# Two transformer layers: Nyström and windowed attention with routed expert feed-forward

A Trainium2 kernel in raw Bass, and a series of changes to it. Each change is traced through the code, then its result is given.

The residual `x` stays in SBUF as 16 tiles of 128 tokens, and six blocks (three expert feed-forwards in two weight sets, a Nyström attention, a windowed attention and a last feed-forward) update it in place. In each expert loop SP loads weights into two `wbuf` buffers, PE writes gate, up and down products into alternating PSUM banks, ScalarE applies Silu, and DVE multiplies and accumulates into `x`; one pass of `body` covers two experts over four groups of 512 tokens. The Nyström block runs six Newton steps on `A` and `y` for each batch element, with PE forming products, ScalarE scaling `A` and DVE combining them. `skew` interleaves the stages of a software pipeline, and after the opening `nc.all_engine_barrier()` the order between engines comes from `Track` semaphores: `mark` increments it on an instruction and `need` makes an engine wait for a count.

## The inputs

The reference program's inputs, by name, type and shape:

~~~text
L0_attn_x: float32 [4, 512, 128]
L0_attn_w_qkv: float32 [128, 384]
L0_attn_w_proj: float32 [128, 128]
L0_ffn_Wg: float32 [8, 128, 128]
L0_ffn_Wu: float32 [8, 128, 128]
L0_ffn_Wd: float32 [8, 128, 128]
L0_ffn_Wr: float32 [128, 8]
L0_ffn_temperature: float32 [1]
L1_attn_Wq: float32 [128, 128]
L1_attn_bq: float32 [128]
L1_attn_Wk: float32 [128, 128]
L1_attn_bk: float32 [128]
L1_attn_Wv: float32 [128, 128]
L1_attn_bv: float32 [128]
L1_attn_Wo: float32 [128, 128]
L1_attn_bo: float32 [128]
L1_ffn_router_w: float32 [32, 128]
L1_ffn_router_bias: float32 [32]
L1_ffn_gate_w: float32 [32, 128, 128]
L1_ffn_up_w: float32 [32, 128, 128]
L1_ffn_down_w: float32 [32, 128, 128]
L1_ffn_sgate_w: float32 [512, 128]
L1_ffn_sup_w: float32 [512, 128]
L1_ffn_sdown_w: float32 [128, 512]
~~~

## The kernel

This version passes the check below.

~~~python
import math
from contextlib import ExitStack, contextmanager
import numpy as np
import concourse.bass as bass
from concourse import mybir
F32 = mybir.dt.float32
U32 = mybir.dt.uint32
ALU = mybir.AluOpType
ACT = mybir.ActivationFunctionType
AX = mybir.AxisListType.X
P = 128
class Track:
    def __init__(self, sem, step=1):
        self.sem, self.step = sem, step
        self.base, self.local, self.per_iter, self.i = 0, 0, None, None
    def now(self):
        if self.i is None:
            return self.sem, self.base + self.local
        return self.sem, self.i * self.per_iter + (self.base + self.local)
    def mark(self, instruction):
        instruction.then_inc(self.sem, self.step)
        self.local += self.step
        return self.now()
def need(engine, *values):
    for sem, value in values:
        if sem is not None and not (isinstance(value, int) and value <= 0):
            engine.wait_ge(sem, value)
def skew(n, *stages):
    for t in range(n + len(stages) - 1):
        for k, stage in enumerate(stages):
            if 0 <= t - k < n:
                stage(t - k)
@contextmanager
def loop(nc, count, marks):
    with nc.Fori(0, count) as i:
        for t, n in marks.items():
            t.base, t.local, t.per_iter, t.i = t.base + t.local, 0, n * t.step, i
        yield i
        wrong = {t.sem.name: t.local // t.step for t, n in marks.items() if t.local != n * t.step}
        assert not wrong, f"marks per iteration: {wrong}"
        for t in marks:
            t.base, t.local, t.i = t.base + count * t.per_iter, 0, None
def build(nc, a, out):
    B, S, D = a["x"].shape
    T = B * S
    NT = T // P
    TB = S // P
    GW = 4 * P
    NG = T // GW
    PE, DVE, SCL, POOL, SP = nc.tensor, nc.vector, nc.scalar, nc.gpsimd, nc.sync
    with ExitStack() as ctx:
        tracks = {}
        def sb(name, shape, dt=F32):
            return ctx.enter_context(nc.sbuf_tensor(name, shape, dt))
        def track(name, step=1):
            if name not in tracks:
                tracks[name] = Track(ctx.enter_context(nc.semaphore(name)), step)
            return tracks[name]
        for name in LOOP_TRACKS:
            t = track(name, 16 if "load" in name else 1)
            SP.sem_inc(t.sem, t.step)
            t.local = t.step
        nc.all_engine_barrier()
        bank = [ctx.enter_context(nc.psum_tensor(f"bank{n}", [P, 512], F32)) for n in range(8)]
        x = sb("x", [P, NT, D])
        xn = sb("xn", [P, NT, D])
        xnT = sb("xnT", [P, T])
        ident = sb("ident", [P, P])
        ident2 = sb("ident2", [P, 64])
        headmask = sb("headmask", [P, 16])
        blockones = sb("blockones", [P, P])
        iota_e = sb("iota_e", [P, 32])
        stats = sb("stats", [P, NT, 6])
        mv = sb("mv", [P, NT, 2])
        rstd = sb("rstd", [P, NT])
        s_x = track("x_loaded", 16)
        s_w = track("small_loaded", 16)
        s_c = track("const_pool")
        s_cv = track("const_dve")
        xr = a["x"].rearrange("b (t p) d -> p (b t) d", p=P)
        s_x.mark(SP.dma_start(x[:, :, :], xr))
        def load(name, shape, src):
            t = sb(name, shape)
            s_w.mark(SCL.dma_start(t[:], src))
            return t
        Wr0 = load("Wr0", [D, 8], a["Wr"])
        temp = load("temp", [P, 1], a["temp"].rearrange("(o a) -> o a", o=1).broadcast_to([P, 1]))
        wqkv = load("wqkv", [D, 3 * D], a["wqkv"])
        wproj = load("wproj", [D, D], a["wproj"])
        Wr1 = load("Wr1", [D, 32], a["WrT"])
        rbias = load("rbias", [P, 32], a["rbias"].rearrange("(o a) -> o a", o=1).broadcast_to([P, 32]))
        wq1, wk1, wv1, wo1 = (load(n, [D, D], a[n]) for n in ("Wq", "Wk", "Wv", "Wo"))
        bq1, bk1 = (load(n, [D, 1], a[n].rearrange("(d o) -> d o", o=1)) for n in ("bq", "bk"))
        bv1, bo1 = (load(n, [P, D], a[n].rearrange("(o d) -> o d", o=1).broadcast_to([P, D])) for n in ("bv", "bo"))
        s_c.mark(POOL.memset(ident[:, :], 0.0))
        s_c.mark(POOL.memset(ident2[:, :], 0.0))
        s_c.mark(POOL.memset(headmask[:, :], 1.0))
        s_c.mark(POOL.iota(iota_e[:, :], pattern=[[1, 32]], base=0, channel_multiplier=0,
                           allow_small_or_imprecise_dtypes=True))
        need(POOL, s_c.now())
        s_c.mark(POOL.affine_select(out=ident[:, :], in_=ident[:, :], compare_op=ALU.not_equal, fill=1.0,
                                    base=0, pattern=[[-1, P]], channel_multiplier=1))
        for base in (0, -64):
            s_c.mark(POOL.affine_select(out=ident2[:, :], in_=ident2[:, :], compare_op=ALU.not_equal, fill=1.0,
                                        base=base, pattern=[[-1, 64]], channel_multiplier=1))
            need(POOL, s_c.now())
        s_c.mark(POOL.affine_select(out=headmask[:, :], in_=headmask[:, :], compare_op=ALU.is_ge, fill=0.0,
                                    base=0, pattern=[[-8, 16]], channel_multiplier=1))
        need(POOL, s_c.now())
        s_c.mark(POOL.affine_select(out=headmask[:, :], in_=headmask[:, :], compare_op=ALU.is_ge, fill=0.0,
                                    base=7, pattern=[[8, 16]], channel_multiplier=-1))
        mhalf = sb("mhalf", [P, NT])
        s_c.mark(POOL.memset(mhalf[:, :], -0.5))
        s_cv.mark(DVE.memset(blockones[0:64, 0:64], 1.0))
        s_cv.mark(DVE.memset(blockones[0:64, 64:P], 0.0))
        s_cv.mark(DVE.memset(blockones[64:P, 0:64], 0.0))
        s_cv.mark(DVE.memset(blockones[64:P, 64:P], 1.0))
        need(DVE, s_w.now())
        s_cv.mark(DVE.reciprocal(temp[:, 0:1], temp[:, 0:1]))
        for e in (PE, SCL, DVE):
            need(e, s_c.now(), s_cv.now(), s_w.now(), s_x.now())
        need(POOL, s_cv.now(), s_w.now(), s_x.now())
        s_res = track("x_updated")
        s_ln = {n: track(f"ln_{n}") for n in ("stats", "pow", "norm", "transposed", "evacuated")}
        def layernorm_T(updated, banks=(bank[6], bank[7])):
            done, pow_at = [None] * NG, [None] * NG
            def statistics(g):
                ts = range(4 * g, 4 * g + 4)
                need(DVE, updated[g])
                for t in ts:
                    v = s_ln["stats"].mark(DVE.bn_stats(out=stats[:, t, :], in_=x[:, t, :]))
                need(DVE, v)
                for t in ts:
                    v = s_ln["stats"].mark(DVE.bn_aggr(out=mv[:, t, :], in_=stats[:, t, :]))
                need(DVE, v)
                r = rstd[:, 4 * g:4 * g + 4]
                need(POOL, s_ln["stats"].mark(DVE.tensor_scalar(r, mv[:, 4 * g:4 * g + 4, 1], 1e-5, None, ALU.add)))
                pow_at[g] = s_ln["pow"].mark(POOL.tensor_tensor(r, r, mhalf[:, 4 * g:4 * g + 4], ALU.pow))
            def normalise(g):
                need(DVE, pow_at[g])
                if g == 0:
                    need(DVE, s_ln["transposed"].now())
                for t in range(4 * g, 4 * g + 4):
                    v = s_ln["norm"].mark(DVE.tensor_scalar(xn[:, t, :], x[:, t, :], mv[:, t, 0:1], rstd[:, t:t + 1],
                                                            ALU.subtract, ALU.mult))
                b = banks[g % 2]
                need(PE, v, updated[g], done[g - 2] if g > 1 else (None, 0))
                for t in range(4 * g, 4 * g + 4):
                    last = PE.transpose(b[:, t % 4 * P:(t % 4 + 1) * P], xn[:, t, :], ident[:, :])
                need(SCL, s_ln["transposed"].mark(last))
                done[g] = s_ln["evacuated"].mark(SCL.copy(xnT[:, g * GW:(g + 1) * GW], b[:, :]))
            skew(NG, statistics, normalise)
            return done
        wbuf = [sb(f"wbuf{p}", [P, 3, P]) for p in range(2)]
        sg = [sb(f"sg{p}", [P, GW]) for p in range(2)]
        hT = [sb(f"hT{p}", [P, GW]) for p in range(2)]
        wtab = sb("wtab", [P, NT, 36])
        def expert_loop(E, weights, tag, ready):
            ld = [track(f"expert_load{p}", 16) for p in range(2)]
            gate, up, down = track("expert_gate"), track("expert_up"), track("expert_down")
            silu, hid, acc = track("expert_silu"), track("expert_hidden"), s_res
            psG, psU, psO = bank[0:2], bank[2:4], bank[4:6]
            def load(e, p):
                need(SP, down.now())
                ld[p].mark(SP.dma_start(wbuf[p][:, :, :], weights[bass.ds(e, 1), :, :, :]
                                        .rearrange("o p k n -> p (o k) n")))
            def gate_up(p, g, q, gate_free, up_free, hid_loaded):
                cols = slice(g * GW, (g + 1) * GW)
                need(PE, gate_free, hid_loaded)
                gate.mark(PE.matmul(psG[q][:, :], wbuf[p][:, 0, :], xnT[:, cols], start=True, stop=True))
                need(PE, up_free)
                up.mark(PE.matmul(psU[q][:, :], wbuf[p][:, 1, :], xnT[:, cols], start=True, stop=True))
            def finish(e, p, g, q, gate_at, up_at, sg_free, hT_free, acc_before):
                need(SCL, gate_at, sg_free)
                s = silu.mark(SCL.activation(sg[q][:, :], psG[q][:, :], ACT.Silu))
                need(DVE, s, up_at, hT_free)
                h = hid.mark(DVE.tensor_tensor(hT[q][:, :], sg[q][:, :], psU[q][:, :], ALU.mult))
                need(PE, h, acc_before)
                for j in range(4):
                    last = PE.matmul(psO[q][:, j * P:(j + 1) * P], hT[q][:, j * P:(j + 1) * P],
                                     wbuf[p][:, 2, :], start=True, stop=True)
                d = down.mark(last)
                return d
            def add(e, g, q, d):
                need(DVE, d)
                for j in range(4):
                    t = 4 * g + j
                    last = DVE.scalar_tensor_tensor(out=x[:, t, :], in0=psO[q][:, j * P:(j + 1) * P],
                                                    scalar=wtab[:, t, bass.ds(e, 1)], in1=x[:, t, :],
                                                    op0=ALU.mult, op1=ALU.add)
                return acc.mark(last)
            load(0, 0)
            load(1, 1)
            need(PE, ready)
            need(DVE, *([ready]))
            gate_up(0, 0, 0, (None, 0), (None, 0), ld[0].now())
            def body(i, last_pair):
                G = [gate.now()]
                U = [up.now()]
                SI, HI, AC = [silu.now()], [hid.now()], [acc.now()]
                DN = [down.now()]
                loaded1 = ld[1].now()
                for s in range(8):
                    p, g, q = s // 4, s % 4, s % 2
                    e = i * 2 + p
                    last_step = last_pair and s == 7
                    if not last_step:
                        n = s + 1
                        if n == 4:
                            hl = loaded1
                        elif n == 8:
                            hl = ld[0].now()
                        else:
                            hl = (None, 0)
                        gate_up(0 if n in range(4) or n == 8 else 1, n % 4, n % 2, SI[-1], HI[-1], hl)
                        G.append(gate.now())
                        U.append(up.now())
                    d = finish(e, p, g, q, G[s], U[s], HI[-2] if len(HI) > 1 else HI[0],
                               DN[-2] if len(DN) > 1 else DN[0], AC[max(s - 1, 0)])
                    SI.append(silu.now())
                    HI.append(hid.now())
                    DN.append(d)
                    if s:
                        AC.append(add(*pending))
                    pending = (e, g, q, d)
                    if s == 7:
                        AC.append(add(*pending))
                    if s in (3, 7) and not last_pair:
                        load(i * 2 + 2 + p, p)
                return AC[-NG:]
            with loop(nc, E // 2 - 1, {gate: 8, up: 8, down: 8, silu: 8, hid: 8, acc: 8, ld[0]: 1, ld[1]: 1}) as i:
                body(i, False)
            return body(E // 2 - 1, True)
        r = {n: sb(f"r_{n}", [P, NT, 32]) for n in ("a", "b", "c", "d")}
        top = sb("top", [P, NT, 8])
        topi = sb("topi", [P, NT, 8], U32)
        topf = sb("topf", [P, NT, 8])
        red = {n: sb(f"red_{n}", [P, NT]) for n in ("a", "b", "c", "d")}
        def chained(tr, engine, instruction):
            v = tr.mark(instruction)
            need(engine, v)
            return v
        def logits(W, E, xT_at, tag):
            pe = track("route_logits")
            need(PE, *xT_at)
            for t in range(NT):
                last = PE.matmul(bank[2][:, t * E:(t + 1) * E], xnT[:, t * P:(t + 1) * P], W[:, :],
                                 start=True, stop=True)
            return pe.mark(last)
        def bcast(ap2, n):
            return ap2.unsqueeze(2).broadcast_to([P, NT, n])
        def top_mask(tr, scores, E, k, mask, tmp):
            for t in range(NT):
                v = tr.mark(DVE.max(out=top[:, t, :], in_=scores[:, t, 0:E]))
            need(DVE, v)
            for t in range(NT):
                v = tr.mark(DVE.max_index(out=topi[:, t, :], in_max=top[:, t, :], in_values=scores[:, t, 0:E]))
            need(DVE, v)
            chained(tr, DVE, DVE.tensor_copy(topf[:, :, :], topi[:, :, :]))
            io = iota_e[:, 0:E].unsqueeze(1).broadcast_to([P, NT, E])
            for n in range(k):
                dst = mask if n == 0 else tmp
                chained(tr, DVE, DVE.tensor_tensor(dst[:, :, 0:E], io, bcast(topf[:, :, n], E), ALU.is_equal))
                if n:
                    chained(tr, DVE, DVE.tensor_tensor(mask[:, :, 0:E], mask[:, :, 0:E], tmp[:, :, 0:E], ALU.add))
        def ffn0(tag, updated):
            E = 8
            CENTER, LOWER, UPPER = 1.0 / math.e, 0.5 - math.log(4.0 / 3.0), 0.5
            xT = layernorm_T(updated)
            dv, ac = track(f"route_dve"), track(f"route_act")
            lg = logits(Wr0, E, xT, tag)
            z, inh, w, fb = (r[n][:, :, 0:E] for n in "abcd")
            ps = bank[2][:, 0:NT * E].rearrange("p (t e) -> p t e", e=E)
            need(DVE, lg)
            v = dv.mark(DVE.tensor_scalar(z, ps, temp[:, 0:1], None, ALU.mult))
            need(SCL, v)
            v = ac.mark(SCL.activation(z, z, ACT.Exp, scale=-1.0))
            need(DVE, v)
            c = lambda ins: chained(dv, DVE, ins)
            c(DVE.tensor_scalar(z, z, 1.0, None, ALU.add))
            c(DVE.reciprocal(inh, z))
            c(DVE.tensor_scalar(z, inh, CENTER, None, ALU.subtract))
            c(DVE.tensor_scalar(w, z, -1.0, None, ALU.mult))
            v = c(DVE.tensor_tensor(z, z, w, ALU.max))
            need(SCL, v)
            ac.mark(SCL.activation(w, z, ACT.Exp, scale=-10.0))
            v = ac.mark(SCL.activation(fb, z, ACT.Exp, scale=-1.0 / 0.3))
            need(DVE, v)
            c(DVE.tensor_scalar(z, inh, LOWER, None, ALU.is_ge))
            c(DVE.tensor_tensor(w, w, z, ALU.mult))
            c(DVE.tensor_scalar(z, inh, UPPER, None, ALU.is_le))
            c(DVE.tensor_tensor(w, w, z, ALU.mult))
            c(DVE.tensor_reduce(out=red["a"][:, :], in_=w, axis=AX, op=ALU.add))
            c(DVE.tensor_scalar(red["a"][:, :], red["a"][:, :], 1e-8, None, ALU.is_lt))
            c(DVE.tensor_scalar(red["b"][:, :], red["a"][:, :], -1.0, 1.0, ALU.mult, ALU.add))
            top_mask(dv, r["d"], E, 2, r["a"], r["b"])
            c(DVE.tensor_tensor(fb, fb, z, ALU.mult))
            c(DVE.tensor_reduce(out=red["c"][:, :], in_=fb, axis=AX, op=ALU.add))
            c(DVE.tensor_scalar(red["c"][:, :], red["c"][:, :], 1e-8, None, ALU.max))
            c(DVE.reciprocal(red["c"][:, :], red["c"][:, :]))
            c(DVE.tensor_tensor(red["c"][:, :], red["c"][:, :], red["a"][:, :], ALU.mult))
            c(DVE.tensor_tensor(fb, fb, bcast(red["c"][:, :], E), ALU.mult))
            c(DVE.tensor_tensor(w, w, bcast(red["b"][:, :], E), ALU.mult))
            c(DVE.tensor_tensor(w, w, fb, ALU.add))
            c(DVE.tensor_reduce(out=red["c"][:, :], in_=w, axis=AX, op=ALU.add))
            c(DVE.tensor_scalar(red["c"][:, :], red["c"][:, :], 1e-8, None, ALU.max))
            c(DVE.reciprocal(red["c"][:, :], red["c"][:, :]))
            c(DVE.tensor_scalar(red["c"][:, :], red["c"][:, :], 0.5, None, ALU.mult))
            v = c(DVE.tensor_tensor(wtab[:, :, 0:E], w, bcast(red["c"][:, :], E), ALU.mult))
            return expert_loop(E, a["ffn0_w"], tag, v)
        def ffn1(tag, updated):
            E = 32
            xT = layernorm_T(updated)
            dv, ac = track(f"route_dve"), track(f"route_act")
            lg = logits(Wr1, E, xT, tag)
            z, w, sc = (r[n][:, :, :] for n in "abd")
            ps = bank[2][:, 0:NT * E].rearrange("p (t e) -> p t e", e=E)
            need(DVE, lg)
            c = lambda ins: chained(dv, DVE, ins)
            c(DVE.tensor_tensor(z, ps, rbias[:, :].unsqueeze(1).broadcast_to([P, NT, E]), ALU.add))
            c(DVE.tensor_reduce(out=red["a"][:, :], in_=z, axis=AX, op=ALU.max))
            v = c(DVE.tensor_tensor(z, z, bcast(red["a"][:, :], E), ALU.subtract))
            need(SCL, v)
            v = ac.mark(SCL.activation(z, z, ACT.Exp))
            need(DVE, v)
            c(DVE.tensor_reduce(out=red["a"][:, :], in_=z, axis=AX, op=ALU.add))
            c(DVE.reciprocal(red["a"][:, :], red["a"][:, :]))
            c(DVE.tensor_tensor(sc, z, bcast(red["a"][:, :], E), ALU.mult))
            top_mask(dv, r["d"], E, 4, r["a"], r["b"])
            c(DVE.tensor_tensor(sc, sc, z, ALU.mult))
            c(DVE.tensor_reduce(out=red["a"][:, :], in_=sc, axis=AX, op=ALU.add))
            c(DVE.tensor_scalar(red["a"][:, :], red["a"][:, :], 1e-12, None, ALU.max))
            c(DVE.reciprocal(red["a"][:, :], red["a"][:, :]))
            c(DVE.tensor_scalar(red["a"][:, :], red["a"][:, :], 0.5, None, ALU.mult))
            c(DVE.tensor_tensor(wtab[:, :, 0:E], sc, bcast(red["a"][:, :], E), ALU.mult))
            v = c(DVE.memset(wtab[:, :, E:E + 4], 0.5))
            return expert_loop(E + 4, a["ffn1_w"], tag, v)
        H, HD, M = 16, 8, 64
        NK = H // 2
        R = S // M
        qT, kT = sb("qT", [P, T]), sb("kT", [P, T])
        v_sb = sb("v_sb", [P, NT, D])
        klm, qlm = sb("klm", [P, B, M]), sb("qlm", [P, B, M])
        QB, KB = sb("QB", [P, B, H * M]), sb("KB", [P, B, H * M])
        m1 = [sb(f"m1_{p}", [P, NK]) for p in range(2)]
        r1 = sb("r1", [P, NK, 2])
        E3, E3T = sg, hT
        m3, s3 = sb("m3", [P, B, NK]), sb("s3", [P, B, NK])
        m2, s2, rden = sb("m2", [P, NK]), sb("s2", [P, NK]), sb("rden", [P, B, NK])
        K = [sb(f"K{b}", [P, NK, M]) for b in range(B)]
        KT = sb("KT", [P, NK, M])
        E1 = [sb(f"E1_{p}", [P, H * M]) for p in range(2)]
        E1T = [sb(f"E1T_{p}", [P, NK, P]) for p in range(2)]
        TC = M + HD
        A, Q = ([sb(f"{n}{b}", [P, NK, TC]) for b in range(B)] for n in ("A", "Q"))
        y = [A[b][:, :, M:TC] for b in range(B)]
        A_part = [sb(f"A_part{b}", [P, NK, M]) for b in range(B)]
        y_part = [sb(f"y_part{b}", [P, NK, HD]) for b in range(B)]
        WC = 2 * HD + 2
        WB = sb("WB", [P, B, NK, WC])
        sv = [sb(f"sv{p}", [P, D]) for p in range(2)]
        svT = [sb(f"svT{p}", [P, D]) for p in range(2)]
        HALF = [slice(0, 64), slice(64, P)]
        pe, dv, ac, po = track("attn_pe"), track("attn_dve"), track("attn_act"), track("attn_pool")
        newton = [{n: track(f"newton{b}_{n}") for n in ("pe", "dve", "act")} for b in range(B)]
        def V(ins):
            return chained(dv, DVE, ins)
        def m8(ap2):
            return ap2.unsqueeze(2).broadcast_to([P, NK, M])
        def pv(b):
            return b[:, :].rearrange("p (k m) -> p k m", m=M)
        def pairs(ap2):
            return ap2.unsqueeze(1).broadcast_to([P, NK, M])
        def attn0_constants():
            chained(po, POOL, POOL.memset(WB[:, :, :, :], 0.0))
            need(POOL, po.now())
            chained(po, POOL, POOL.memset(WB[0:64, :, :, 2 * HD:2 * HD + 1], 1.0))
            v = chained(po, POOL, POOL.memset(WB[64:P, :, :, 2 * HD + 1:WC], 1.0))
            for e in (DVE, SCL, PE):
                need(e, v)
        def attn0(updated):
            xT = layernorm_T(updated)
            for e in (DVE, SCL, PE, POOL):
                need(e, updated[-1])
            q_at, k_at, v_at, QB_at, KB_at, klm_at, proj = ([None] * B for _ in range(7))
            free = {}
            def project(b):
                cols = slice(b * S, (b + 1) * S)
                bq, bk, bv = bank[3 * (b % 2)], bank[3 * (b % 2) + 1], bank[3 * (b % 2) + 2]
                need(PE, xT[b], *free.get(b - 2, ()))
                pq = pe.mark(PE.matmul(bq[:, :], wqkv[:, 0:D], xnT[:, cols], start=True, stop=True))
                pk = pe.mark(PE.matmul(bk[:, :], wqkv[:, D:2 * D], xnT[:, cols], start=True, stop=True))
                for j in range(TB):
                    t = b * TB + j
                    last = PE.matmul(bv[:, j * P:(j + 1) * P], xnT[:, t * P:(t + 1) * P], wqkv[:, 2 * D:3 * D],
                                     start=True, stop=True)
                pvv = pe.mark(last)
                need(SCL, pq)
                q_at[b] = ac.mark(SCL.mul(qT[:, cols], bq[:, :], HD ** -0.5))
                need(DVE, pk)
                k_at[b] = dv.mark(DVE.tensor_copy(kT[:, cols], bk[:, :]))
                need(SCL, pvv)
                v_at[b] = ac.mark(SCL.copy(v_sb[:, b * TB:(b + 1) * TB, :], bv[:, :].rearrange("p (j d) -> p j d", d=D)))
                free[b] = (q_at[b], k_at[b], v_at[b])
            def landmarks(b):
                cols = slice(b * S, (b + 1) * S)
                need(DVE, q_at[b], k_at[b])
                for src, lm in ((qT, qlm), (kT, klm)):
                    dv.mark(DVE.tensor_reduce(out=lm[:, b, :], in_=src[:, cols].rearrange("p (m r) -> p m r", r=R), axis=AX, op=ALU.add))
                need(DVE, dv.now())
                for lm in (qlm, klm):
                    klm_at[b] = dv.mark(DVE.tensor_scalar(lm[:, b, :], lm[:, b, :], 1.0 / R, None, ALU.mult))
                need(DVE, dv.now())
                need(POOL, dv.now())
                hm = headmask[:, :].unsqueeze(2).broadcast_to([P, H, M])
                for eng, tr, lm, dst, at in ((DVE, dv, qlm, QB, QB_at), (POOL, po, klm, KB, KB_at)):
                    at[b] = chained(tr, eng, eng.tensor_tensor(dst[:, b, :].rearrange("p (h m) -> p h m", m=M),
                                                      lm[:, b, :].unsqueeze(1).broadcast_to([P, H, M]), hm, ALU.mult))
            skew(B, project, landmarks)
            Qp = lambda b, k: QB[:, b, k * 2 * M:(k + 1) * 2 * M]
            e3_at, e3T_free, s_free, t_free, sc_at, tr_at, kv_done = {}, {}, {}, {}, {}, {}, {}
            bankK, bank2 = bank[4], bank[5]
            fronts = (q_at[-1], k_at[-1], v_at[-1])
            def scores3(i):
                b, k = divmod(i, NK)
                need(PE, QB_at[b], k_at[b], s_free.get(i - 2, fronts[0]), fronts[1], fronts[2])
                sc_at[i] = pe.mark(PE.matmul(bank[i % 2][:, :], Qp(b, k), kT[:, b * S:(b + 1) * S], start=True, stop=True))
                need(DVE, sc_at[i])
                v = dv.mark(DVE.tensor_reduce(out=m3[:, b, k:k + 1], in_=bank[i % 2][:, :], axis=AX, op=ALU.max, negate=True))
                need(SCL, v, tr_at.get(i - 2, (None, 0)))
                e3_at[i] = s_free[i] = ac.mark(SCL.activation(E3[i % 2][:, :], bank[i % 2][:, :], ACT.Exp,
                                                              bias=m3[:, b, k:k + 1], accum_out=s3[:, b, k:k + 1]))
            def transpose3(i):
                b, k = divmod(i, NK)
                bt = bank[2 + i % 2]
                need(PE, e3_at[i], t_free.get(i - 2, (None, 0)))
                for j in range(TB):
                    last = PE.transpose(bt[:, j * P:(j + 1) * P], E3[i % 2][:, j * P:(j + 1) * P], ident[:, :])
                tr_at[i] = pe.mark(last)
                eng, tr = ((SCL, ac), (DVE, dv))[i % 2]
                need(eng, tr_at[i], kv_done.get(i - 2, (None, 0)))
                cp = SCL.copy(E3T[i % 2][:, :], bt[:, :]) if eng is SCL else DVE.tensor_copy(E3T[i % 2][:, :], bt[:, :])
                t_free[i] = tr.mark(cp)
            def values3(i):
                b, k = divmod(i, NK)
                need(PE, t_free[i])
                for j in range(TB):
                    last = PE.matmul(bankK[:, (b * NK + k) * 16:(b * NK + k + 1) * 16], E3T[i % 2][:, j * P:(j + 1) * P],
                                     v_sb[:, b * TB + j, k * 16:(k + 1) * 16], start=(j == 0), stop=(j == TB - 1))
                kv_done[i] = pe.mark(last)
            k2 = {}
            def kernel2(i):
                b, step = divmod(i, NK)
                kc = K[b]
                if step == 0:
                    need(PE, k2.get("A", fronts[2]), klm_at[b])
                    for k in range(NK):
                        last = PE.matmul(bank2[:, k * M:(k + 1) * M], Qp(b, k), klm[:, b, :], start=True, stop=True)
                    need(DVE, pe.mark(last))
                    V(DVE.tensor_reduce(out=m2[:, :], in_=pv(bank2), axis=AX, op=ALU.max))
                    k2["sub"] = dv.mark(DVE.tensor_tensor(kc[:, :, :], pv(bank2), m8(m2[:, :]), ALU.subtract))
                elif step == 1:
                    need(SCL, k2["sub"])
                    k2["exp"] = ac.mark(SCL.activation(kc[:, :, :], kc[:, :, :], ACT.Exp))
                elif step == 2:
                    need(DVE, k2["exp"])
                    V(DVE.tensor_reduce(out=s2[:, :], in_=kc[:, :, :], axis=AX, op=ALU.add))
                    V(DVE.reciprocal(s2[:, :], s2[:, :]))
                    k2["K"] = dv.mark(DVE.tensor_tensor(kc[:, :, :], kc[:, :, :], m8(s2[:, :]), ALU.mult))
                elif step == 4:
                    need(PE, k2["K"], k2["sub"], k2.get("KT", (None, 0)))
                    k2["sum"] = pe.mark(PE.matmul(bank2[:, :], blockones[:, :], kc[:, :, :], start=True, stop=True))
                    for k in range(NK):
                        for r in HALF:
                            last = PE.matmul(bank[6][r, k * M:(k + 1) * M], kc[r, k, :], ident2[r, :], start=True, stop=True)
                    k2["kt"] = pe.mark(last)
                    need(DVE, k2["sum"])
                    V(DVE.tensor_reduce(out=rden[:, b, :], in_=pv(bank2), axis=AX, op=ALU.max))
                    k2["rden"] = V(DVE.reciprocal(rden[:, b, :], rden[:, b, :]))
                    need(SCL, k2["kt"])
                    k2["KT"] = ac.mark(SCL.copy(KT[:, :, :], pv(bank[6])))
                elif step == 6:
                    need(PE, k2["KT"], k2["rden"])
                    for k in range(NK):
                        for r in HALF:
                            last = PE.matmul(bank2[r, k * M:(k + 1) * M], KT[r, k, :], KT[r, k, :], start=True, stop=True)
                    need(DVE, pe.mark(last))
                    k2["A"] = V(DVE.tensor_tensor(A[b][:, :, 0:M], pv(bank2), m8(rden[:, b, :]), ALU.mult))
            skew(B * NK, scores3, transpose3, values3, kernel2)
            need(DVE, kv_done[B * NK - 1], ac.now())
            V(DVE.reciprocal(s3[:, :, :], s3[:, :, :]))
            kv = bankK[:, :].rearrange("p (g d) -> p g d", d=2 * HD)
            for h, r in enumerate(HALF):
                for b in range(B):
                    y_at = V(DVE.tensor_tensor(A[b][r, :, M:TC], kv[r, b * NK:(b + 1) * NK, HD * h:HD * h + HD],
                                        s3[r, b, :].unsqueeze(2).broadcast_to([64, NK, HD]), ALU.mult))
            need(PE, y_at)
            need(SCL, y_at)
            def mat(b, h):
                return bank[b + 4 * h][:, 0:4 * TC].rearrange("p (k c) -> p k c", c=TC)[:, :, 0:M]
            def vec(b, h):
                return bank[b + 4 * h][:, 0:4 * TC].rearrange("p (k c) -> p k c", c=TC)[:, :, M:TC]
            def square(b, X, c0):
                for k in range(NK):
                    for r in HALF:
                        c = k % 4 * TC
                        last = PE.matmul(bank[b + 4 * (k // 4)][r, c + c0:c + TC], X[r, k, 0:M], X[r, k, c0:TC],
                                         start=True, stop=True)
                return newton[b]["pe"].mark(last)
            def combine(out, in0, scalar, in1, op1):
                return DVE.scalar_tensor_tensor(out=out, in0=in0, scalar=scalar, in1=in1, op0=ALU.mult, op1=op1)
            def newton_step(last_step):
                for b in range(B):
                    need(PE, newton[b]["dve"].now())
                    sq = square(b, A[b], 0)
                    if not last_step:
                        need(SCL, newton[b]["dve"].now())
                        need(DVE, newton[b]["act"].mark(SCL.mul(A_part[b][:, :, :], A[b][:, :, 0:M], 13 / 4)))
                    need(DVE, sq)
                    for h in range(2):
                        ks = slice(4 * h, 4 * h + 4)
                        combine(Q[b][:, ks, 0:M], A[b][:, ks, 0:M], -3.5, mat(b, h), ALU.add)
                        combine(Q[b][:, ks, M:TC], y[b][:, ks, :], 3.5, vec(b, h), ALU.subtract)
                        last = combine(y_part[b][:, ks, :], y[b][:, ks, :], 13 / 2.75, vec(b, h), ALU.subtract)
                        if not last_step:
                            last = combine(A_part[b][:, ks, :], mat(b, h), -2.75 / 4, A_part[b][:, ks, :], ALU.add)
                    newton[b]["dve"].mark(last)
                for b in range(B):
                    need(PE, newton[b]["dve"].now())
                    need(DVE, square(b, Q[b], M if last_step else 0))
                    for h in range(2):
                        ks = slice(4 * h, 4 * h + 4)
                        if not last_step:
                            combine(A[b][:, ks, 0:M], mat(b, h), -0.25, A_part[b][:, ks, :], ALU.add)
                        last = combine(y[b][:, ks, :], y_part[b][:, ks, :], 2.75, vec(b, h), ALU.add)
                    need(DVE, newton[b]["dve"].mark(last))
            for n in range(6):
                newton_step(n == 5)
            for b in range(B):
                need(PE, newton[b]["dve"].now())
                for k in range(NK):
                    for r in HALF:
                        last = PE.matmul(bank[b][r, k * HD:(k + 1) * HD], K[b][r, k, :], A[b][r, k, M:TC], start=True, stop=True)
                need(DVE, pe.mark(last))
                for h, r in enumerate(HALF):
                    WB_at = dv.mark(DVE.scalar_tensor_tensor(
                        out=WB[r, b, :, HD * h:HD * h + HD], in0=bank[b][r, 0:NK * HD].rearrange("p (k d) -> p k d", d=HD),
                        scalar=0.25 ** 6, in1=rden[r, b, :].unsqueeze(2).broadcast_to([64, NK, HD]), op0=ALU.mult, op1=ALU.mult))
            need(PE, dv.now(), *(n["dve"].now() for n in newton))
            e1_at, h_free, c_done, t1_free, sv_done, sv_free, svT_done, svT_ev, pr_done = ({} for _ in range(9))
            def scores1(t):
                b, j = divmod(t, TB)
                need(PE, KB_at[b], q_at[b])
                for h in range(2):
                    i = 2 * t + h
                    need(PE, h_free.get(i - 3, (None, 0)))
                    at = pe.mark(PE.matmul(bank[i % 3][:, :], qT[:, t * P:(t + 1) * P], KB[:, b, h * 512:(h + 1) * 512], start=True, stop=True))
                    need(DVE, at, c_done.get(t - 2, (None, 0)))
                    V(DVE.tensor_reduce(out=m1[h][:, :], in_=pv(bank[i % 3]), axis=AX, op=ALU.max))
                    h_free[i] = dv.mark(DVE.tensor_tensor(E1[t % 2][:, h * 512:(h + 1) * 512].rearrange("p (k m) -> p k m", m=M),
                                                          pv(bank[i % 3]), m8(m1[h][:, :]), ALU.subtract))
                    need(SCL, h_free[i])
                    e1_at[t] = ac.mark(SCL.activation(E1[t % 2][:, h * 512:(h + 1) * 512], E1[t % 2][:, h * 512:(h + 1) * 512], ACT.Exp))
            def transpose1(t):
                need(PE, e1_at[t])
                for h in range(2):
                    need(PE, t1_free.get((t - 1, h), (None, 0)))
                    for k in range(4):
                        last = PE.transpose(bank[3 + h][:, k * P:(k + 1) * P], E1[t % 2][:, (4 * h + k) * P:(4 * h + k + 1) * P], ident[:, :])
                    c_done[t] = pe.mark(last)
                    need(SCL, c_done[t], sv_done.get(t - 2, (None, 0)))
                    t1_free[t, h] = ac.mark(SCL.copy(E1T[t % 2][:, 4 * h:4 * h + 4, :], bank[3 + h][:, :].rearrange("p (k t) -> p k t", t=P)))
            def values1(t):
                b = t // TB
                need(PE, t1_free[t, 1], sv_free.get(t - 1, (None, 0)))
                for k in range(NK):
                    last = PE.matmul(bank[5][:, k * WC:(k + 1) * WC], E1T[t % 2][:, k, :], WB[:, b, k, :], start=True, stop=True)
                sv_done[t] = pe.mark(last)
                o = bank[5][:, 0:NK * WC].rearrange("p (k c) -> p k c", c=WC)
                need(DVE, sv_done[t], svT_done.get(t - 2, (None, 0)))
                V(DVE.reciprocal(r1[:, :, :], o[:, :, 2 * HD:WC]))
                sv_free[t] = dv.mark(DVE.tensor_tensor(sv[t % 2][:, :].rearrange("p (k h d) -> p k h d", h=2, d=HD),
                                                       o[:, :, 0:2 * HD].rearrange("p k (h d) -> p k h d", d=HD),
                                                       r1[:, :, :].unsqueeze(3).broadcast_to([P, NK, 2, HD]), ALU.mult))
            def transpose_sv(t):
                need(PE, sv_free[t], svT_ev.get(t - 1, (None, 0)))
                svT_done[t] = pe.mark(PE.transpose(bank[6][:, 0:P], sv[t % 2][:, :], ident[:, :]))
                need(SCL, svT_done[t], pr_done.get(t - 2, (None, 0)))
                svT_ev[t] = ac.mark(SCL.copy(svT[t % 2][:, :], bank[6][:, 0:P]))
            res = {}
            def output(t):
                need(PE, svT_ev[t], res.get(t - 1, (None, 0)))
                pr_done[t] = pe.mark(PE.matmul(bank[7][:, 0:D], svT[t % 2][:, :], wproj[:, :], start=True, stop=True))
                need(DVE, pr_done[t])
                res[t] = s_res.mark(DVE.tensor_tensor(x[:, t, :], bank[7][:, 0:D], x[:, t, :], ALU.add))
            skew(NT, scores1, transpose1, values1, transpose_sv, output)
            return [res[TB * b + TB - 1] for b in range(B)]
        NW = 2 * S // P - 1
        Ew = [sb(f"Ew{p}", [P, P]) for p in range(3)]
        EwT = [sb(f"EwT{p}", [P, P]) for p in range(2)]
        mw, sw = sb("mw", [P, B * NW]), sb("sw", [P, B * NW])
        bqs = sb("bqs", [P, 1])
        oT = [sb(f"oT{p}", [P, S]) for p in range(2)]
        ORDER = [w for w in range(0, NW, 2)] + [w for w in range(1, NW, 2)]
        def attn1(updated):
            SC = 1.0 / math.sqrt(8.0)
            xT = layernorm_T(updated)
            for e in (DVE, SCL, PE, POOL):
                need(e, updated[-1])
            vw = QB
            V(DVE.tensor_scalar(bqs[:, :], bq1[:, :], SC, None, ALU.mult))
            need(SCL, dv.now())
            q_at, k_at, v_at = ([None] * B for _ in range(3))
            def project(b):
                cols = slice(b * S, (b + 1) * S)
                need(PE, xT[b])
                if b:
                    need(PE, q_at[b - 1], k_at[b - 1])
                pq = pe.mark(PE.matmul(bank[0][:, :], wq1[:, :], xnT[:, cols], start=True, stop=True))
                pk = pe.mark(PE.matmul(bank[1][:, :], wk1[:, :], xnT[:, cols], start=True, stop=True))
                need(SCL, pq)
                q_at[b] = ac.mark(SCL.activation(qT[:, cols], bank[0][:, :], ACT.Identity, bias=bqs[:, 0:1], scale=SC))
                need(SCL, pk)
                k_at[b] = ac.mark(SCL.activation(kT[:, cols], bank[1][:, :], ACT.Identity, bias=bk1[:, 0:1]))
                for g, n in ((0, 4), (1, NW - 4)):
                    bk = bank[2 + 2 * (b % 2) + g]
                    if b > 1:
                        need(PE, v_at[b - 2])
                    for w in range(n):
                        c = b * S + (4 * g + w) * 64
                        last = PE.matmul(bk[:, w * P:(w + 1) * P], xnT[:, c:c + P], wv1[:, :], start=True, stop=True)
                    need(DVE, pe.mark(last))
                    v_at[b] = dv.mark(DVE.tensor_tensor(vw[:, b, 4 * g * D:(4 * g + n) * D].rearrange("p (w d) -> p w d", d=D),
                                                        bk[:, 0:n * P].rearrange("p (w d) -> p w d", d=D),
                                                        bv1[:, :].unsqueeze(1).broadcast_to([P, n, D]), ALU.add))
            for b in range(B):
                project(b)
            need(PE, dv.now(), ac.now())
            s_at, n_at, t_at, c_at, o_at, res = ({} for _ in range(6))
            def scores(i):
                b, n = divmod(i, NW)
                w = ORDER[n]
                win = slice(b * S + w * 64, b * S + w * 64 + P)
                bs, e = bank[i % 2], Ew[i % 3]
                need(PE, s_at.get(i - 2, (None, 0)))
                need(DVE, pe.mark(PE.matmul(bs[:, 0:P], qT[:, win], kT[:, win], start=True, stop=True)))
                v = dv.mark(DVE.tensor_reduce(out=mw[:, i:i + 1], in_=bs[:, 0:P], axis=AX, op=ALU.max, negate=True))
                need(SCL, v, t_at.get(i - 3, (None, 0)))
                s_at[i] = ac.mark(SCL.activation(e[:, :], bs[:, 0:P], ACT.Exp, bias=mw[:, i:i + 1], accum_out=sw[:, i:i + 1]))
            def normalise(i):
                e = Ew[i % 3]
                need(DVE, s_at[i])
                V(DVE.reciprocal(sw[:, i:i + 1], sw[:, i:i + 1]))
                n_at[i] = dv.mark(DVE.tensor_scalar(e[:, :], e[:, :], sw[:, i:i + 1], None, ALU.mult))
            def transposed(i):
                need(PE, n_at[i], c_at.get(i - 2, (None, 0)))
                t_at[i] = pe.mark(PE.transpose(bank[2 + i % 2][:, 0:P], Ew[i % 3][:, :], ident[:, :]))
                need(SCL, t_at[i], o_at.get(i - 2, (None, 0)))
                c_at[i] = ac.mark(SCL.copy(EwT[i % 2][:, :], bank[2 + i % 2][:, 0:P]))
            ev = {}
            def values(i):
                b, n = divmod(i, NW)
                w = ORDER[n]
                bo = bank[4 + b % 2]
                need(PE, c_at[i], ev.get(b - 2, (None, 0)))
                o_at[i] = pe.mark(PE.matmul(bo[:, w * 64:w * 64 + P], vw[:, b, w * D:(w + 1) * D], EwT[i % 2][:, :],
                                            start=(n == 0), stop=(n == NW - 1), skip_group_check=True))
                if n == NW - 1:
                    need(SCL, o_at[i], res.get(b - 2, (None, 0)))
                    o = oT[b % 2]
                    SCL.copy(o[:, 0:64], bo[:, 0:64])
                    SCL.mul(o[:, 64:S - 64], bo[:, 64:S - 64], 0.5)
                    ev[b] = ac.mark(SCL.copy(o[:, S - 64:S], bo[:, S - 64:S]))
            def output(i):
                b, n = divmod(i, NW)
                if n != NW - 1:
                    return
                bo = bank[6 + b % 2]
                need(PE, ev[b], res.get(b - 2, (None, 0)))
                for j in range(TB):
                    last = PE.matmul(bo[:, j * P:(j + 1) * P], oT[b % 2][:, j * P:(j + 1) * P], wo1[:, :], start=True, stop=True)
                need(DVE, pe.mark(last))
                xs = x[:, b * TB:(b + 1) * TB, :]
                V(DVE.tensor_tensor(xs, bo[:, :].rearrange("p (j d) -> p j d", d=D), xs, ALU.add))
                res[b] = s_res.mark(DVE.tensor_tensor(xs, xs, bo1[:, :].unsqueeze(1).broadcast_to([P, TB, D]), ALU.add))
            skew(B * NW, scores, normalise, transposed, values, output)
            return [res[b] for b in range(B)]
        attn0_constants()
        up = [s_x.now()] * NG
        up = ffn0("f0a", up)
        up = attn0(up)
        up = ffn0("f0b", up)
        up = ffn1("f1a", up)
        up = attn1(up)
        up = ffn1("f1b", up)
        s_out = track("stored", 16)
        need(SP, s_res.now())
        s_out.mark(SP.dma_start(out.rearrange("b (t p) d -> p (b t) d", p=P), x[:, :, :]))
        need(SP, s_out.now())
LOOP_TRACKS = ("expert_load0 expert_load1 expert_gate expert_up expert_down expert_silu expert_hidden "
               "x_updated").split()
_X = "x wqkv wproj Wr temp WrT rbias Wq Wk Wv Wo bq bk bv bo ffn0_w ffn1_w".split()
def kernel(**inputs):
    import numpy as _np
    import concourse.bacc as _bacc
    from concourse import mybir as _mybir
    from concourse.bass_utils import run_bass_kernel_spmd as _run
    i = {k: _np.asarray(v) for k, v in inputs.items()}
    t = lambda w: w.transpose(0, 2, 1)
    rows = lambda w: w.reshape(4, P, w.shape[1])
    g0, u0, d0 = (i[f"L0_ffn_{n}"] for n in ("Wg", "Wu", "Wd"))
    g1 = _np.concatenate([t(i["L1_ffn_gate_w"]), t(rows(i["L1_ffn_sgate_w"]))])
    u1 = _np.concatenate([t(i["L1_ffn_up_w"]), t(rows(i["L1_ffn_sup_w"]))])
    d1 = _np.concatenate([t(i["L1_ffn_down_w"]), i["L1_ffn_sdown_w"].T.reshape(4, P, P)])
    a = {
        "x": i["L0_attn_x"], "wqkv": i["L0_attn_w_qkv"], "wproj": i["L0_attn_w_proj"],
        "Wr": i["L0_ffn_Wr"], "temp": i["L0_ffn_temperature"],
        "WrT": i["L1_ffn_router_w"].T, "rbias": i["L1_ffn_router_bias"],
        "Wq": i["L1_attn_Wq"], "Wk": i["L1_attn_Wk"], "Wv": i["L1_attn_Wv"], "Wo": i["L1_attn_Wo"],
        "bq": i["L1_attn_bq"], "bk": i["L1_attn_bk"], "bv": i["L1_attn_bv"], "bo": i["L1_attn_bo"],
        "ffn0_w": _np.stack([g0, u0, d0], axis=2),
        "ffn1_w": _np.stack([g1, u1, d1], axis=2),
    }
    nc = _bacc.Bacc("TRN2", target_bir_lowering=False, num_devices=1)
    arrays, aps = {}, {}
    for name in _X:
        v = _np.ascontiguousarray(a[name])
        arrays[f"in_{name}"] = v
        aps[name] = nc.dram_tensor(f"in_{name}", v.shape, _mybir.dt.from_np(v.dtype), kind="ExternalInput").ap()
    out = nc.dram_tensor("out", a["x"].shape, _mybir.dt.float32, kind="ExternalOutput").ap()
    build(nc, aps, out)
    return _run(nc, [arrays], core_ids=[0]).results[0]["out"]
~~~

## The check

Each version is built for the chip and then run in the instruction-level simulator with its race detector on. The run must end, and the outputs must be finite and agree with the reference within bounds. A version can fail by a data race (a PSUM bank conflict among them), a semaphore race, a deadlock, NaN or inf, wrong values, a read of memory that it has not written, or a refusal by the build. The simulator fills memory that was never written with NaN and refuses most reads of bytes that still belong to an earlier tile.

## Change 1, to the kernel above

~~~diff
--- before.py
+++ after.py
@@ -220,11 +220,7 @@
                     SI.append(silu.now())
                     HI.append(hid.now())
                     DN.append(d)
-                    if s:
-                        AC.append(add(*pending))
-                    pending = (e, g, q, d)
-                    if s == 7:
-                        AC.append(add(*pending))
+                    AC.append(add(e, g, q, d))
                     if s in (3, 7) and not last_pair:
                         load(i * 2 + 2 + p, p)
                 return AC[-NG:]
~~~

Each step of the expert loop's `body` now calls `add` for its own group right after `finish`, where for steps 0 to 6 it previously ran one step late through `pending`. Two things are to be checked: whether `AC[max(s - 1, 0)]` still names the `add` that last read `psO[q]`, and whether DVE's wait on `d` ahead of the next `hid` multiply leaves every engine able to proceed.

On entry to step `s`, `AC` holds `acc.now()` followed by the adds of steps 0 to `s-1`. `AC[max(s - 1, 0)]` is therefore the entry value at steps 0 and 1, and the add of step `s-2` from step 2 on. Step `s` writes `psO[s % 2]`. Its last reader is the add of step `s-2`, or at steps 0 and 1 the add of step 6 or 7 of the previous iteration, which `acc.now()` counts. The index names the right add at all eight steps, `acc` still gets 8 marks, and `AC[-NG:]` is still the adds of steps 4 to 7.

DVE's stream is now the multiply of step `s`, the wait on its `d`, the add, then the multiply of `s+1`. PE issues gate and up of `s+1` before the down matmuls of `s`, and those wait on `h` of step `s` and the add of `s-2`, both ahead of the wait on `d` in DVE's stream. The next multiply needs that `up`, a silu gated by the multiply of `s-1`, and `d` of `s-1`. Every wait points to earlier work, so no circle forms.

Verdict: it passes the check.

Result: the version passed the check.

## Change 2, to the kernel above

~~~diff
--- before.py
+++ after.py
@@ -352,14 +352,16 @@
         E1 = [sb(f"E1_{p}", [P, H * M]) for p in range(2)]
         E1T = [sb(f"E1T_{p}", [P, NK, P]) for p in range(2)]
         TC = M + HD
-        A, Q = ([sb(f"{n}{b}", [P, NK, TC]) for b in range(B)] for n in ("A", "Q"))
+        A, Tz = ([sb(f"{n}{b}", [P, NK, TC]) for b in range(B)] for n in ("A", "Tz"))
         y = [A[b][:, :, M:TC] for b in range(B)]
+        A2 = [sb(f"A2_{b}", [P, NK, M]) for b in range(B)]
         A_part = [sb(f"A_part{b}", [P, NK, M]) for b in range(B)]
         y_part = [sb(f"y_part{b}", [P, NK, HD]) for b in range(B)]
         WC = 2 * HD + 2
         WB = sb("WB", [P, B, NK, WC])
         sv = [sb(f"sv{p}", [P, D]) for p in range(2)]
         svT = [sb(f"svT{p}", [P, D]) for p in range(2)]
+        I15 = sb("I15", [P, M])
         HALF = [slice(0, 64), slice(64, P)]
         pe, dv, ac, po = track("attn_pe"), track("attn_dve"), track("attn_act"), track("attn_pool")
         newton = [{n: track(f"newton{b}_{n}") for n in ("pe", "dve", "act")} for b in range(B)]
@@ -500,39 +502,46 @@
                 return bank[b + 4 * h][:, 0:4 * TC].rearrange("p (k c) -> p k c", c=TC)[:, :, 0:M]
             def vec(b, h):
                 return bank[b + 4 * h][:, 0:4 * TC].rearrange("p (k c) -> p k c", c=TC)[:, :, M:TC]
-            def square(b, X, c0):
+            def product(b, left, right, c0):
                 for k in range(NK):
                     for r in HALF:
                         c = k % 4 * TC
-                        last = PE.matmul(bank[b + 4 * (k // 4)][r, c + c0:c + TC], X[r, k, 0:M], X[r, k, c0:TC],
+                        last = PE.matmul(bank[b + 4 * (k // 4)][r, c + c0:c + TC], left[r, k, 0:M], right[r, k, c0:TC],
                                          start=True, stop=True)
                 return newton[b]["pe"].mark(last)
-            def combine(out, in0, scalar, in1, op1):
-                return DVE.scalar_tensor_tensor(out=out, in0=in0, scalar=scalar, in1=in1, op0=ALU.mult, op1=op1)
             def newton_step(last_step):
                 for b in range(B):
                     need(PE, newton[b]["dve"].now())
-                    sq = square(b, A[b], 0)
+                    sq = product(b, A[b], A[b], 0)
                     if not last_step:
                         need(SCL, newton[b]["dve"].now())
-                        need(DVE, newton[b]["act"].mark(SCL.mul(A_part[b][:, :, :], A[b][:, :, 0:M], 13 / 4)))
+                        SCL.mul(A_part[b][:, :, :], A[b][:, :, 0:M], 13 / 4)
+                        DVE.scalar_tensor_tensor(out=Tz[b][:, :, 0:M], in0=A[b][:, :, 0:M], scalar=7.0, in1=pairs(I15[:, :]),
+                                                 op0=ALU.mult, op1=ALU.subtract)
                     need(DVE, sq)
                     for h in range(2):
                         ks = slice(4 * h, 4 * h + 4)
-                        combine(Q[b][:, ks, 0:M], A[b][:, ks, 0:M], -3.5, mat(b, h), ALU.add)
-                        combine(Q[b][:, ks, M:TC], y[b][:, ks, :], 3.5, vec(b, h), ALU.subtract)
-                        last = combine(y_part[b][:, ks, :], y[b][:, ks, :], 13 / 2.75, vec(b, h), ALU.subtract)
-                        if not last_step:
-                            last = combine(A_part[b][:, ks, :], mat(b, h), -2.75 / 4, A_part[b][:, ks, :], ALU.add)
-                    newton[b]["dve"].mark(last)
+                        DVE.scalar_tensor_tensor(out=Tz[b][:, ks, M:TC], in0=y[b][:, ks, :], scalar=7.0, in1=vec(b, h),
+                                                 op0=ALU.mult, op1=ALU.subtract)
+                        last = DVE.scalar_tensor_tensor(out=y_part[b][:, ks, :], in0=y[b][:, ks, :], scalar=13 / 15, in1=vec(b, h),
+                                                        op0=ALU.mult, op1=ALU.subtract)
+                    need(SCL, newton[b]["dve"].mark(last))
+                    for h in range(2):
+                        last = SCL.copy(A2[b][:, 4 * h:4 * h + 4, :], mat(b, h))
+                    squared = newton[b]["act"].mark(last)
+                    if not last_step:
+                        need(DVE, squared)
+                        newton[b]["dve"].mark(DVE.tensor_tensor(Tz[b][:, :, 0:M], Tz[b][:, :, 0:M], A2[b][:, :, :], ALU.subtract))
                 for b in range(B):
-                    need(PE, newton[b]["dve"].now())
-                    need(DVE, square(b, Q[b], M if last_step else 0))
+                    need(PE, newton[b]["dve"].now(), newton[b]["act"].now())
+                    need(DVE, product(b, A2[b], Tz[b], M if last_step else 0))
                     for h in range(2):
                         ks = slice(4 * h, 4 * h + 4)
                         if not last_step:
-                            combine(A[b][:, ks, 0:M], mat(b, h), -0.25, A_part[b][:, ks, :], ALU.add)
-                        last = combine(y[b][:, ks, :], y_part[b][:, ks, :], 2.75, vec(b, h), ALU.add)
+                            DVE.scalar_tensor_tensor(out=A[b][:, ks, 0:M], in0=mat(b, h), scalar=0.25, in1=A_part[b][:, ks, :],
+                                                     op0=ALU.mult, op1=ALU.add)
+                        last = DVE.scalar_tensor_tensor(out=y[b][:, ks, :], in0=y_part[b][:, ks, :], scalar=15.0, in1=vec(b, h),
+                                                        op0=ALU.mult, op1=ALU.add)
                     need(DVE, newton[b]["dve"].mark(last))
             for n in range(6):
                 newton_step(n == 5)
~~~

The Newton step is rewritten around `product`, with `A2` holding the square, `Tz` replacing `Q`, and a new `I15` tile subtracted when `Tz` is formed. Two things are to be checked: whether the waits among SCL, DVE and PE order every access to `A2`, `Tz` and `A_part`, and whether `I15` is written with its constant before `pairs(I15[:, :])` is read.

`A2[b]` is written by two `SCL.copy` instructions behind `need(SCL, newton[b]["dve"].mark(last))`. DVE reads it after `need(DVE, squared)`, and PE after its wait on `newton[b]["act"].now()`. DVE writes `Tz[b]`, PE waits on `newton[b]["dve"].now()` to read it, and DVE waits for that product before the next step rewrites it. `SCL.mul` fills `A_part[b]` ahead of the copies in ScalarE's queue, a strict FIFO by the Trainium skill's PSUM page, and DVE reads it behind the product that waited for those copies. These three buffers are ordered.

`I15 = sb("I15", [P, M])` reserves 64 columns on 128 partitions and stores nothing. `attn0_constants` fills `WB` alone, and the only other line naming the tile is the operand `in1=pairs(I15[:, :])`. DVE reaches it in the first Newton step at `b` equal to 0, where `last_step` is false.

That instruction reads bytes of `I15` which no instruction has stored. The simulator holds NaN there; on a chip, whatever those bytes hold would stand in for the constant and spoil the polynomial.

Verdict: it reads memory that it has not written, or goes out of bounds.

Result: the version read memory that it had not written, or went out of bounds.

~~~text
RuntimeError: Attempt to read data for sbuf tensor I15 (id: 99) accessed memory that's uninitialized
~~~

## Change 3, to the kernel above

~~~diff
--- before.py
+++ after.py
@@ -352,14 +352,16 @@
         E1 = [sb(f"E1_{p}", [P, H * M]) for p in range(2)]
         E1T = [sb(f"E1T_{p}", [P, NK, P]) for p in range(2)]
         TC = M + HD
-        A, Q = ([sb(f"{n}{b}", [P, NK, TC]) for b in range(B)] for n in ("A", "Q"))
+        A, Tz = ([sb(f"{n}{b}", [P, NK, TC]) for b in range(B)] for n in ("A", "Tz"))
         y = [A[b][:, :, M:TC] for b in range(B)]
+        A2 = [sb(f"A2_{b}", [P, NK, M]) for b in range(B)]
         A_part = [sb(f"A_part{b}", [P, NK, M]) for b in range(B)]
         y_part = [sb(f"y_part{b}", [P, NK, HD]) for b in range(B)]
         WC = 2 * HD + 2
         WB = sb("WB", [P, B, NK, WC])
         sv = [sb(f"sv{p}", [P, D]) for p in range(2)]
         svT = [sb(f"svT{p}", [P, D]) for p in range(2)]
+        I15 = sb("I15", [P, M])
         HALF = [slice(0, 64), slice(64, P)]
         pe, dv, ac, po = track("attn_pe"), track("attn_dve"), track("attn_act"), track("attn_pool")
         newton = [{n: track(f"newton{b}_{n}") for n in ("pe", "dve", "act")} for b in range(B)]
@@ -376,8 +378,10 @@
             need(POOL, po.now())
             chained(po, POOL, POOL.memset(WB[0:64, :, :, 2 * HD:2 * HD + 1], 1.0))
             v = chained(po, POOL, POOL.memset(WB[64:P, :, :, 2 * HD + 1:WC], 1.0))
-            for e in (DVE, SCL, PE):
-                need(e, v)
+            dv.mark(DVE.tensor_scalar(I15[:, :], ident2[:, :], 15.0, None, ALU.mult))
+            need(DVE, dv.now(), v)
+            need(SCL, dv.now(), v)
+            need(PE, dv.now(), v)
         def attn0(updated):
             xT = layernorm_T(updated)
             for e in (DVE, SCL, PE, POOL):
@@ -500,39 +504,46 @@
                 return bank[b + 4 * h][:, 0:4 * TC].rearrange("p (k c) -> p k c", c=TC)[:, :, 0:M]
             def vec(b, h):
                 return bank[b + 4 * h][:, 0:4 * TC].rearrange("p (k c) -> p k c", c=TC)[:, :, M:TC]
-            def square(b, X, c0):
+            def product(b, left, right, c0):
                 for k in range(NK):
                     for r in HALF:
                         c = k % 4 * TC
-                        last = PE.matmul(bank[b + 4 * (k // 4)][r, c + c0:c + TC], X[r, k, 0:M], X[r, k, c0:TC],
+                        last = PE.matmul(bank[b + 4 * (k // 4)][r, c + c0:c + TC], left[r, k, 0:M], right[r, k, c0:TC],
                                          start=True, stop=True)
                 return newton[b]["pe"].mark(last)
-            def combine(out, in0, scalar, in1, op1):
-                return DVE.scalar_tensor_tensor(out=out, in0=in0, scalar=scalar, in1=in1, op0=ALU.mult, op1=op1)
             def newton_step(last_step):
                 for b in range(B):
                     need(PE, newton[b]["dve"].now())
-                    sq = square(b, A[b], 0)
+                    sq = product(b, A[b], A[b], 0)
                     if not last_step:
                         need(SCL, newton[b]["dve"].now())
-                        need(DVE, newton[b]["act"].mark(SCL.mul(A_part[b][:, :, :], A[b][:, :, 0:M], 13 / 4)))
+                        SCL.mul(A_part[b][:, :, :], A[b][:, :, 0:M], 13 / 4)
+                        DVE.scalar_tensor_tensor(out=Tz[b][:, :, 0:M], in0=A[b][:, :, 0:M], scalar=7.0, in1=pairs(I15[:, :]),
+                                                 op0=ALU.mult, op1=ALU.subtract)
                     need(DVE, sq)
                     for h in range(2):
                         ks = slice(4 * h, 4 * h + 4)
-                        combine(Q[b][:, ks, 0:M], A[b][:, ks, 0:M], -3.5, mat(b, h), ALU.add)
-                        combine(Q[b][:, ks, M:TC], y[b][:, ks, :], 3.5, vec(b, h), ALU.subtract)
-                        last = combine(y_part[b][:, ks, :], y[b][:, ks, :], 13 / 2.75, vec(b, h), ALU.subtract)
-                        if not last_step:
-                            last = combine(A_part[b][:, ks, :], mat(b, h), -2.75 / 4, A_part[b][:, ks, :], ALU.add)
-                    newton[b]["dve"].mark(last)
+                        DVE.scalar_tensor_tensor(out=Tz[b][:, ks, M:TC], in0=y[b][:, ks, :], scalar=7.0, in1=vec(b, h),
+                                                 op0=ALU.mult, op1=ALU.subtract)
+                        last = DVE.scalar_tensor_tensor(out=y_part[b][:, ks, :], in0=y[b][:, ks, :], scalar=13 / 15, in1=vec(b, h),
+                                                        op0=ALU.mult, op1=ALU.subtract)
+                    need(SCL, newton[b]["dve"].mark(last))
+                    for h in range(2):
+                        last = SCL.copy(A2[b][:, 4 * h:4 * h + 4, :], mat(b, h))
+                    squared = newton[b]["act"].mark(last)
+                    if not last_step:
+                        need(DVE, squared)
+                        newton[b]["dve"].mark(DVE.tensor_tensor(Tz[b][:, :, 0:M], Tz[b][:, :, 0:M], A2[b][:, :, :], ALU.subtract))
                 for b in range(B):
-                    need(PE, newton[b]["dve"].now())
-                    need(DVE, square(b, Q[b], M if last_step else 0))
+                    need(PE, newton[b]["dve"].now(), newton[b]["act"].now())
+                    need(DVE, product(b, A2[b], Tz[b], M if last_step else 0))
                     for h in range(2):
                         ks = slice(4 * h, 4 * h + 4)
                         if not last_step:
-                            combine(A[b][:, ks, 0:M], mat(b, h), -0.25, A_part[b][:, ks, :], ALU.add)
-                        last = combine(y[b][:, ks, :], y_part[b][:, ks, :], 2.75, vec(b, h), ALU.add)
+                            DVE.scalar_tensor_tensor(out=A[b][:, ks, 0:M], in0=mat(b, h), scalar=0.25, in1=A_part[b][:, ks, :],
+                                                     op0=ALU.mult, op1=ALU.add)
+                        last = DVE.scalar_tensor_tensor(out=y[b][:, ks, :], in0=y_part[b][:, ks, :], scalar=15.0, in1=vec(b, h),
+                                                        op0=ALU.mult, op1=ALU.add)
                     need(DVE, newton[b]["dve"].mark(last))
             for n in range(6):
                 newton_step(n == 5)
~~~

The Newton step is rewritten around `product`, `A2` and `Tz` in place of `square` and `Q`, and `attn0_constants` fills a new `I15` from `ident2`. Two things are to be checked: whether the new scalars and operands yield the same polynomial update of `A` and `y`, and whether the `newton[b]` `dve` and `act` waits order every access to `A2`, `Tz` and `A_part`.

The kernel above forms -0.25·(A² - 3.5A)² + 13/4·A - 2.75/4·A², which expands to 0.25·(13A - 15A² + 7A³ - A⁴). Here `Tz` is 7A - 15I - A², and 0.25·A²·`Tz` + 13/4·A has the same four terms. For `y`, 15·(13/15·y - Ay) + A²(7y - Ay) is 13y - 15Ay + 7A²y - A³y, which the old scalars 2.75 and 3.5 also give. `I15` is 15 times `ident2`, a unit diagonal in each 64-partition half, and `need(DVE, dv.now(), v)` holds DVE until it is stored. The update is the same polynomial.

SCL writes `A2[b]` after DVE's mark; DVE had already waited for the previous product, the last PE reader of `A2[b]` and `Tz[b]`. The subtraction waits on `squared`, which follows that mark and so the first `Tz` writes. PE waits on both `dve` and `act`. `SCL.mul` precedes the marked copies in ScalarE's strict FIFO (the Trainium skill's PSUM page), so DVE's read of `A_part[b]` behind the product finds it written. Its next rewrite waits on `newton[b]["dve"].now()`, counted after that read. Every access is ordered.

Verdict: it passes the check.

Result: the version passed the check.

## Change 4, to the kernel above

~~~diff
--- before.py
+++ after.py
@@ -531,8 +531,10 @@
                     for h in range(2):
                         ks = slice(4 * h, 4 * h + 4)
                         if not last_step:
-                            combine(A[b][:, ks, 0:M], mat(b, h), -0.25, A_part[b][:, ks, :], ALU.add)
-                        last = combine(y[b][:, ks, :], y_part[b][:, ks, :], 2.75, vec(b, h), ALU.add)
+                            DVE.scalar_tensor_tensor(out=A[b][:, ks, 0:M], in0=mat(b, h), scalar=0.25, in1=A_part[b][:, ks, :],
+                                                     op0=ALU.mult, op1=ALU.add)
+                        last = DVE.scalar_tensor_tensor(out=y[b][:, ks, :], in0=y_part[b][:, ks, :], scalar=15.0, in1=vec(b, h),
+                                                        op0=ALU.mult, op1=ALU.add)
                     need(DVE, newton[b]["dve"].mark(last))
             for n in range(6):
                 newton_step(n == 5)
~~~

The closing updates of `A` and `y` in `newton_step` call `DVE.scalar_tensor_tensor` directly, with scalars 0.25 and 15.0 in place of -0.25 and 2.75. Two things are to be checked: whether the waits before these instructions still cover their reads of `A_part`, `y_part` and the banks, and whether the scalars match what `Q`, `A_part` and `y_part` hold when they run.

`combine` is itself a `DVE.scalar_tensor_tensor` with `op0=ALU.mult`, and the direct calls keep its operands and destinations. `need(DVE, square(b, Q[b], M if last_step else 0))` still stands in front of them. PE began that square after `newton[b]["dve"].now()`, the mark behind the last writes of `A_part[b]` and `y_part[b]`. The reads of both tiles and of the banks are covered.

The first half of the step still makes `Q` = A² - 3.5A, `A_part` = 13/4·A - 2.75/4·A² and `y_part` = 13/2.75·y - Ay. With -0.25 the new `A` is 0.25·(13A - 15A² + 7A³ - A⁴), which maps 1 to 1. With 0.25 it is 0.25·(13A + 9.5A² - 7A³ + A⁴), which maps 1 to 4.125.

For `y`, a component on which A is 1 should grow by 2.75·(13/2.75 - 1) - 6.25 = 4 per step, which 0.25 per step undoes; 15.0 makes that about 49.7 in the first step, over twelve times too much. `WB` still applies `0.25 ** 6`, so the inflated `y` passes through `sv` into `x`, and the stored `out` is far off.

Verdict: it gives wrong values.

Result: the version gave wrong values.

~~~text
output 0 (4, 512, 128): relative error 2.161e+10 (under 2e-2 is asked for); farthest at (3, 33, 53): -134665183232.0 for -0.6107934713363647
~~~

## Change 5, to the kernel above

~~~diff
--- before.py
+++ after.py
@@ -216,7 +216,7 @@
                         G.append(gate.now())
                         U.append(up.now())
                     d = finish(e, p, g, q, G[s], U[s], HI[-2] if len(HI) > 1 else HI[0],
-                               DN[-2] if len(DN) > 1 else DN[0], AC[max(s - 1, 0)])
+                               DN[-2] if len(DN) > 1 else DN[0], AC[-2] if len(AC) > 1 else AC[0])
                     SI.append(silu.now())
                     HI.append(hid.now())
                     DN.append(d)
~~~

The `acc_before` value passed to `finish` becomes `AC[-2]`, or `AC[0]` while the list has one entry, where it was `AC[max(s - 1, 0)]`. Two things are to be checked: whether PE's waits on `h` and `acc_before` together place its write of `psO[q]` after the `add` that last read it, and whether that holds at the first steps of each loop iteration.

At step `s` of at least 2, `AC` has `s` entries when `finish` is called: the entry value and the adds of steps 0 to `s-2`. `AC[-2]` is thus the entry value at step 2 and the add of step `s-3` after that, while `psO[s % 2]` was last read by the add of step `s-2`. `acc_before` alone falls one add short. PE also waits on `h`, though, the mark of DVE's multiply for step `s`. DVE's stream is the multiply of `s-1`, the add of `s-2`, the multiply of `s`. The Trainium skill's PSUM page calls VectorE's queue strict FIFO and says an engine-attached increment fires on completion. The add's reads of `psO` enter the pipe ahead of the multiply's, so a finished multiply has them behind it, and PE's write follows them.

At steps 0 and 1 the list has one entry, since nothing is appended at step 0, and `AC[0]` is `acc.now()`. That count includes the previous iteration's adds of steps 6 and 7, the last readers of `psO[0]` and `psO[1]`. Both bank reuses are ordered at every step.

Verdict: it passes the check.

Result: the version passed the check.
